# A change to a kernel

A Trainium2 kernel in raw Bass. Each change is traced through the code before it is run; then its result is given, and at the end why.

## The inputs

From the reference program:

~~~python
kernel_name = 'mk_rec_standalone_d1_rec_r8_3d0e9f'
_drawn_inputs = setup_inputs
def setup_inputs(seed: int=0):
    np.random.seed(seed)
    _w = jnp.asarray
    def _rec_inputs():
        import jax
        import jax.numpy as jnp
        _rk = jax.random.key(seed)
        r_inputs = -0.000520686 + 1.00062 * jax.random.normal(jax.random.fold_in(_rk, 1), (512, 256), jnp.float32)
        return r_inputs
    r_inputs = _rec_inputs()
    def _L0_rec_setup():
        import jax, jax.numpy as jnp
        import numpy as np
        NUM_FIELDS = 32
        EMBED_DIM = 64
        CIN_UNITS = [128, 128, 128]
        BATCH = 1024
        key = jax.random.key(seed)
        ks = jax.random.split(key, 9)
        inputs = jax.random.normal(ks[0], (BATCH, NUM_FIELDS * EMBED_DIM), dtype=jnp.float32)
        W1 = jax.random.normal(ks[1], (CIN_UNITS[0], NUM_FIELDS * NUM_FIELDS), dtype=jnp.float32) * 0.02
        b1 = jax.random.normal(ks[2], (CIN_UNITS[0],), dtype=jnp.float32) * 0.02
        W2 = jax.random.normal(ks[3], (CIN_UNITS[1], NUM_FIELDS * CIN_UNITS[0]), dtype=jnp.float32) * 0.02
        b2 = jax.random.normal(ks[4], (CIN_UNITS[1],), dtype=jnp.float32) * 0.02
        W3 = jax.random.normal(ks[5], (CIN_UNITS[2], NUM_FIELDS * CIN_UNITS[1]), dtype=jnp.float32) * 0.02
        b3 = jax.random.normal(ks[6], (CIN_UNITS[2],), dtype=jnp.float32) * 0.02
        fc_W = jax.random.normal(ks[7], (1, sum(CIN_UNITS)), dtype=jnp.float32) * 0.02
        fc_b = jax.random.normal(ks[8], (1,), dtype=jnp.float32) * 0.02
        return {'inputs': inputs, 'W1': W1, 'b1': b1, 'W2': W2, 'b2': b2, 'W3': W3, 'b3': b3, 'fc_W': fc_W, 'fc_b': fc_b}
    _L0_rec_all = _L0_rec_setup()
    _L0_rec_in = {k: v for k, v in _L0_rec_all.items() if k in ('W1', 'b1', 'W2', 'b2', 'W3', 'b3', 'fc_W', 'fc_b')}
    del _L0_rec_all
    return {'r_inputs': r_inputs, 'L0_rec_W1': _L0_rec_in['W1'], 'L0_rec_b1': _L0_rec_in['b1'], 'L0_rec_W2': _L0_rec_in['W2'], 'L0_rec_b2': _L0_rec_in['b2'], 'L0_rec_W3': _L0_rec_in['W3'], 'L0_rec_b3': _L0_rec_in['b3'], 'L0_rec_fc_W': _L0_rec_in['fc_W'], 'L0_rec_fc_b': _L0_rec_in['fc_b']}
def setup_inputs(seed=0):
    import zlib
    import numpy as np
    out = dict(_drawn_inputs(seed))
    spreads = {}
    factors = {}
    for name, (base, spread) in spreads.items():
        noise = np.random.default_rng([zlib.crc32(name.encode()), seed]).standard_normal(out[name].shape)
        drawn = base * np.exp(spread * noise) if base else spread * noise
        out[name] = jnp.asarray(drawn.astype(out[name].dtype))
    for name, factor in factors.items():
        out[name] = (out[name] * factor).astype(out[name].dtype)
    return out
~~~

## The kernel

This version passes the check below.

~~~python
from contextlib import ExitStack
import concourse.bass as bass
from concourse import mybir
P = 128
B = 64
H = 32
D = 64
M = 128
COLS = B * D
N = 512
CHUNKS = COLS // N
J = 4
TILES = 4
HALF = H // 2
HALVES = 2
PER_HALF = TILES // HALVES
PAIRED = 4
EVEN, LIN = TILES, TILES + 2
W_PARTS, A_PARTS = TILES + 2, TILES + 3
TERM_HI, TERM_LO, TERM_HI2, TERMS = 0, 32, 64, 96
PICKED = 6
X_BUFS = 4
ROUNDS, FIELDS = 4, 4
EXT = H + HALF
FC2_COL = EXT - 1
V_COLS = 64
def cin_kernel(nc, x, xl, xr, w1, w2, w3, vecs, fc_b, out):
    f32 = mybir.dt.float32
    f32r = mybir.dt.float32r
    ALU = mybir.AluOpType
    ACT = mybir.ActivationFunctionType
    AX = mybir.AxisListType
    scratch = nc.dram_tensor("a_by_fields", (EXT * EXT, M), f32, kind="Internal").ap()
    ctx = ExitStack()
    with ctx:
        def sb(name, shape, dt=f32):
            return ctx.enter_context(nc.sbuf_tensor(name, shape, dt))
        def pb(name, shape):
            return ctx.enter_context(nc.psum_tensor(name, shape, f32))
        def sem(name):
            return ctx.enter_context(nc.semaphore(name))
        early = ExitStack()
        def early_sb(name, shape, dt=f32):
            return early.enter_context(nc.sbuf_tensor(name, shape, dt))
        per_chunk = 2 * TILES * N
        early_sb("features_of_chunks_0_to_3", [P, 4 * per_chunk])
        w3_sb = early_sb("w3_sb", [P, H, M])
        w2_sb = early_sb("w2_sb", [P, H * M])
        w1_sb = early_sb("w1_sb", [P, 2, W_PARTS, M])
        f1 = early_sb("f1", [P, A_PARTS, M])
        f2 = early_sb("f2", [P, W_PARTS, M])
        ident = early_sb("ident", [P, P])
        spread = early_sb("spread", [P, PAIRED, P], f32r)
        vt_sb = early_sb("vt_sb", [P, M])
        early_sb("rest_of_chunk_6", [P, per_chunk - (3 * W_PARTS + A_PARTS + 2 + PAIRED) * M])
        x16 = early_sb("x16", [P, 2, N])
        z16_hi = early_sb("z16_hi", [P, N], f32r)
        z16_lo = early_sb("z16_lo", [P, N], f32r)
        at_sb = early_sb("at_sb", [P, ROUNDS, N])
        early.close()
        blank = at_sb[:, 1, :].bitcast(mybir.dt.bfloat16)
        feat = sb("feat", [P, CHUNKS, 2, TILES, N], f32r)
        x1 = sb("x1", [P, CHUNKS, N])
        xs = sb("xs", [P, CHUNKS, N], f32r)
        zz = sb("zz", [TERMS, PAIRED, N], f32r)
        x_in = sb("x_in", [P, X_BUFS, N])
        r_in = sb("r_in", [P, 2, TILES, N])
        w1_hi = sb("w1_hi", [P, W_PARTS, M], f32r)
        w1_lo = sb("w1_lo", [P, TILES, M], f32r)
        a_hi = sb("a_hi", [P, A_PARTS, M], f32r)
        a_lo = sb("a_lo", [P, TILES, M], f32r)
        pick32 = sb("pick32", [P, EXT])
        pick = sb("pick", [P, TILES, P], f32r)
        window = sb("window", [P, 2 * H - 1])
        v_st = sb("v_st", [P, V_COLS])
        v_rep = sb("v_rep", [P, H, 4])
        vec = sb("vec", [P, 6])
        b23 = sb("b23", [P, 2])
        q_sb = sb("q_sb", [P, 1])
        ones = sb("ones", [P, 1])
        xsum = sb("xsum", [P, B])
        total = sb("total", [P, B])
        y_sb = sb("y_sb", [1, B])
        fcb_sb = sb("fcb_sb", [1, 1])
        z_ps = pb("z_ps", [P, 2, PER_HALF, N])
        x1_ps = [pb("x1_ps0", [P, N]), pb("x1_ps1", [P, N])]
        a_ps = pb("a_ps", [P, 2, N])
        vt_ps = a_ps[:, 0, 0:M]
        v_ps = a_ps[:, 1, 0:P]
        q_ps = a_ps[:, 1, N - 1:N]
        y_ps = x1_ps[0][0:1, 0:B]
        x_here = [sem(f"x_here{i}") for i in range(X_BUFS)]
        r_here = [sem(f"r_here{i}") for i in range(2)]
        vec_in, w1_in, x16_in, xp_in = sem("vec_in"), sem("w1_in"), sem("x16_in"), sem("xp_in")
        w3_in = [sem(f"w3_in{i}") for i in range(4)]
        w2_in = [sem(f"w2_in{i}") for i in range(ROUNDS)]
        zz_ready, zz_saved, w1_rest_in, out_done = sem("zz_ready"), sem("zz_saved"), sem("w1_rest_in"), sem("out_done")
        a_out, f_main_in, f_rest_in = sem("a_out"), sem("f_main_in"), sem("f_rest_in")
        xs_hi, xs_lo, picked = sem("xs_hi"), sem("xs_lo"), sem("picked")
        z_done, hi_done = sem("z_done"), sem("hi_done")
        lo_done = [sem("lo_done_a"), sem("lo_done_b")]
        z16_done, hi16_done, lo16_done, xsum_done = sem("z16_done"), sem("hi16_done"), sem("lo16_done"), sem("xsum_done")
        pick32_done, pick_done = sem("pick32_done"), sem("pick_done")
        ident_done, ones_done, window_done = sem("ident_done"), sem("ones_done"), sem("window_done")
        spread_done, blank_done = sem("spread_done"), sem("blank_done")
        zeros_done, fcb_in = sem("zeros_done"), sem("fcb_in")
        fc2_done, b23_done = sem("fc2_done"), sem("b23_done")
        w_sum, w_hi_done, w_lo_done = sem("w_sum"), sem("w_hi_done"), sem("w_lo_done")
        w_rest_sum = sem("w_rest_sum")
        f_sum, a_hi_done, a_lo_done = sem("f_sum"), sem("a_hi_done"), sem("a_lo_done")
        vt_ready, vt_saved, v_ready, v_saved = sem("vt_ready"), sem("vt_saved"), sem("v_ready"), sem("v_saved")
        q_ready, q_saved, a_ready, a_saved = sem("q_ready"), sem("q_saved"), sem("a_ready"), sem("a_saved")
        x1_ready, x1_saved = sem("x1_ready"), sem("x1_saved")
        b_ready, prod_done, acc_done = sem("b_ready"), sem("prod_done"), sem("acc_done")
        last_done = sem("last_done")
        total_done, y_ready, y_done = sem("total_done"), sem("y_ready"), sem("y_done")
        ZEROS, A_OUT, F_MAIN, F_REST = 4, 16 * 12, 16 * 2 * J, 16 * 5
        def of_half(half):
            return slice(half * PER_HALF, (half + 1) * PER_HALF)
        def count(c, half):
            return HALVES * c + half + 1
        def features_free(engine, c):
            if c == 4:
                engine.wait_ge(vt_ready, 1)
            if c == 5:
                engine.wait_ge(a_ready, ROUNDS)
            if c == 6:
                engine.wait_ge(a_lo_done, 2)
                engine.wait_ge(w_lo_done, 2)
                engine.wait_ge(v_ready, 1)
                engine.wait_ge(zz_ready, 2)
            if c == 7:
                engine.wait_ge(xsum_done, 4)
                engine.wait_ge(a_out, A_OUT)
        def field_bank(c, half):
            return z_ps[:, (c + half) % 2, :, :]
        def z_of(c, half):
            if half == 0:
                return field_bank(c, 0)
            if c < PICKED:
                return r_in[:, 1, of_half(c % 2), :]
            return r_in[:, c % 2, of_half(1), :]
        block = ctx.enter_context(nc.Block())
        @block.sync
        def _(sp):
            def load_x(c):
                if c >= X_BUFS:
                    sp.wait_ge(z_done, count(c - X_BUFS, 1))
                    sp.wait_ge(xs_lo, c - X_BUFS + 1)
                sp.dma_start(x_in[:, c % X_BUFS, :], xl[:, c * N:(c + 1) * N]).then_inc(x_here[c % X_BUFS], 16)
            def load_right(c):
                if c % 2 == 0:
                    sp.wait_ge(spread_done, 3)
                else:
                    sp.wait_ge(hi_done, count(PICKED - 1, 1))
                    sp.wait_ge(lo_done[1], PICKED)
                sp.dma_start(r_in[:, c % 2, :, :], xr[c]).then_inc(r_here[c % 2], 16)
            def load_w3(i):
                part = slice(i * 2 * M, (i + 1) * 2 * M)
                sp.dma_start(w3_sb[:, :, :].rearrange("q (g i) o -> q g (i o)", g=4)[:, :, part],
                             w3.rearrange("q (g io) -> q g io", g=4)[:, :, part]).then_inc(w3_in[i], 16)
            def load_w2(t):
                part = slice(t * N, (t + 1) * N)
                sp.dma_start(w2_sb[:, :].rearrange("o (g n) -> o g n", g=2)[:, :, part],
                             w2.rearrange("o (g n) -> o g n", g=2)[:, :, part]).then_inc(w2_in[t], 16)
            def store_a(rows, g, t, left):
                sp.dma_start(bass.AP(scratch.tensor, (left + FIELDS * t) * M, [[EXT * M, rows], [1, FIELDS * M]]),
                             at_sb[64 * g:64 * g + rows, t, :]).then_inc(a_out, 16)
            load_x(0)
            sp.dma_start(w1_sb[:, :, 0:TILES, :], w1[:, :, 0:TILES, :]).then_inc(w1_in, 16)
            load_x(1)
            load_w3(0)
            load_w3(1)
            load_x(2)
            load_w3(2)
            load_w3(3)
            load_x(3)
            load_w2(0)
            load_w2(1)
            load_x(4)
            load_w2(2)
            load_w2(3)
            sp.dma_start(w1_sb[:, :, EVEN:, :], w1[:, :, EVEN:, :]).then_inc(w1_rest_in, 16)
            load_x(5)
            load_x(6)
            for t in range(ROUNDS):
                sp.wait_ge(a_saved, t + 1)
                store_a(EXT, 0, t, 0)
                store_a(EXT, 1, t, HALF)
                store_a(H, 0, t, H)
            sp.wait_ge(zeros_done, ZEROS)
            sp.wait_ge(a_out, A_OUT)
            for j in range(J):
                sp.dma_start(f1[H * j:H * j + H, 0:TILES, :], bass.AP(
                    scratch.tensor, EXT * TILES * j * M, [[(EXT + 1) * M, H], [EXT * M, TILES], [1, M]])).then_inc(f_main_in, 16)
            for e in range(2):
                for f, first in ((f1, HALF * EXT), (f2, HALF)):
                    sp.dma_start(f[e:TERMS:2, EVEN + e, :], bass.AP(
                        scratch.tensor, first * M, [[0, 3], [(EXT + 1) * M, HALF], [1, M]])).then_inc(f_rest_in, 16)
            sp.dma_start(f1[0:TERMS, LIN, :], bass.AP(
                scratch.tensor, FC2_COL * EXT * M, [[0, 3], [M, H], [1, M]])).then_inc(f_rest_in, 16)
            load_right(PICKED)
            sp.wait_ge(lo16_done, 1)
            sp.dma_start(x16[:, :, :].rearrange("p g n -> p (g n)"),
                         x.rearrange("h (c n) -> (h c) n", c=4)).then_inc(xp_in, 16)
            load_x(7)
            load_right(PICKED + 1)
            sp.dma_start(fcb_sb[:, :], fc_b).then_inc(fcb_in, 16)
            sp.wait_ge(y_done, 1)
            sp.dma_start(out, y_sb[:, :]).then_inc(out_done, 16)
            sp.wait_ge(out_done, 16)
        @block.gpsimd
        def _(pool):
            def split_x(c):
                pool.wait_ge(x_here[c % X_BUFS], 16 * (c // X_BUFS + 1))
                pool.wait_ge(xs_hi, c + 1)
                rows = slice(TERM_LO, TERM_LO + H)
                nc.gpsimd.tensor_tensor(xs[rows, c, :], x_in[rows, c % X_BUFS, :], xs[rows, c, :].bitcast(f32),
                                        ALU.subtract).then_inc(xs_lo, 1)
            def lo(c):
                features_free(pool, c)
                pool.wait_ge(hi_done, count(c, 1))
                nc.gpsimd.tensor_tensor(feat[:, c, 1, of_half(1), :], z_of(c, 1),
                                        feat[:, c, 0, of_half(1), :].bitcast(f32), ALU.subtract).then_inc(lo_done[1], 1)
            def gather(c):
                pool.wait_ge(prod_done, c + 1)
                if c > 1:
                    pool.wait_ge(acc_done, c - 1)
                nc.gpsimd.tensor_tensor(x1[:, 0, :], x1[:, 0, :], x1[:, c, :], ALU.add).then_inc(acc_done, 1)
            nc.gpsimd.memset(pick32[:, :], 0.0).then_inc(pick32_done, 1)
            for i, base in enumerate((0, H, -H)):
                pool.wait_ge(pick32_done, i + 1)
                nc.gpsimd.affine_select(out=pick32[0:2 * H, :], in_=pick32[0:2 * H, :], compare_op=ALU.not_equal,
                                        fill=1.0, base=base, pattern=[[-1, EXT]],
                                        channel_multiplier=1).then_inc(pick32_done, 1)
            nc.gpsimd.memset(r_in[:, 0, 0, :], 0.0).then_inc(spread_done, 1)
            nc.gpsimd.memset(window[:, :], 0.0).then_inc(zeros_done, 1)
            nc.gpsimd.memset(v_st[:, :], 0.0).then_inc(zeros_done, 1)
            nc.gpsimd.memset(f1[:, EVEN:LIN, :], 0.0).then_inc(zeros_done, 1)
            nc.gpsimd.memset(f2[:, :, :], 0.0).then_inc(zeros_done, 1)
            nc.gpsimd.memset(ones[:, :], 1.0).then_inc(ones_done, 1)
            nc.gpsimd.memset(ident[:, :], 0.0).then_inc(ident_done, 1)
            pool.wait_ge(ident_done, 1)
            nc.gpsimd.affine_select(out=ident[:, :], in_=ident[:, :], compare_op=ALU.not_equal, fill=1.0,
                                    base=0, pattern=[[-1, P]], channel_multiplier=1).then_inc(ident_done, 1)
            pool.wait_ge(spread_done, 1)
            spread32 = r_in[:, 0, 0, :].rearrange("p (t i h) -> p t i h", t=PAIRED, i=4)
            twice = spread32[:, :, 0:3:2, :]
            nc.gpsimd.affine_select(out=twice, in_=twice, compare_op=ALU.not_equal, fill=1.0, base=0,
                                    pattern=[[-1, PAIRED], [0, 2], [-PAIRED, H]],
                                    channel_multiplier=1).then_inc(spread_done, 1)
            pool.wait_ge(spread_done, 2)
            nc.gpsimd.tensor_copy(spread[:, :, :].rearrange("p t c -> p (t c)"), r_in[:, 0, 0, :]).then_inc(spread_done, 1)
            pool.wait_ge(vec_in, 16)
            pool.wait_ge(zeros_done, 2)
            nc.gpsimd.tensor_copy(window[:, H - 1:H], vec[:, 5:6]).then_inc(window_done, 1)
            nc.gpsimd.tensor_copy(v_st[:, FC2_COL:FC2_COL + 1], vec[:, 4:5]).then_inc(fc2_done, 1)
            nc.gpsimd.tensor_scalar(b23[:, :], vec[:, 1:3], float(D), 0.0, ALU.mult, ALU.add).then_inc(b23_done, 1)
            pool.wait_ge(w1_in, 16)
            nc.gpsimd.tensor_tensor(w1_sb[:, 0, 0:TILES, :], w1_sb[:, 0, 0:TILES, :], w1_sb[:, 1, 0:TILES, :],
                                    ALU.add).then_inc(w_sum, 1)
            pool.wait_ge(hi16_done, 1)
            pool.wait_ge(w_sum, 1)
            nc.gpsimd.tensor_tensor(z16_lo[:, :], x16[:, 0, :], z16_hi[:, :].bitcast(f32),
                                    ALU.subtract).then_inc(lo16_done, 1)
            pool.wait_ge(lo16_done, 1)
            pool.wait_ge(xs_lo, 1)
            split_x(1)
            pool.wait_ge(xs_lo, 2)
            split_x(2)
            pool.wait_ge(xs_lo, 3)
            lo(0)
            pool.wait_ge(lo_done[1], 1)
            split_x(3)
            pool.wait_ge(xs_lo, 4)
            lo(1)
            pool.wait_ge(lo_done[1], 2)
            split_x(4)
            pool.wait_ge(xs_lo, 5)
            lo(2)
            pool.wait_ge(lo_done[1], 3)
            split_x(5)
            pool.wait_ge(xs_lo, 6)
            lo(3)
            lo(4)
            lo(5)
            pool.wait_ge(lo_done[1], 6)
            split_x(6)
            pool.wait_ge(xp_in, 16)
            pool.wait_ge(xs_lo, 7)
            xp = x16[:, :, :].rearrange("p g (d b) -> p (g d) b", b=B)
            left, steps = D // 8, 0
            while left:
                if steps:
                    pool.wait_ge(xsum_done, steps)
                dst = xp[:, 0:left, :] if left > 1 else xsum[:, :].rearrange("p (n b) -> p n b", n=1)
                nc.gpsimd.tensor_tensor(dst, xp[:, 0:left, :], xp[:, left:2 * left, :],
                                        ALU.add).then_inc(xsum_done, 1)
                left, steps = left // 2, steps + 1
            lo(6)
            pool.wait_ge(xsum_done, 4)
            pool.wait_ge(lo_done[1], 7)
            split_x(7)
            pool.wait_ge(xs_lo, CHUNKS)
            lo(7)
            for c in range(1, CHUNKS - 1):
                gather(c)
        @block.scalar
        def _(act):
            def copy(dst, src):
                return nc.scalar.activation(dst, src, ACT.Copy)
            def split_x(c):
                act.wait_ge(x_here[c % X_BUFS], 16 * (c // X_BUFS + 1))
                copy(xs[:, c, :], x_in[:, c % X_BUFS, :]).then_inc(xs_hi, 1)
            def hi(c, half):
                if half == 0:
                    features_free(act, c)
                act.wait_ge(z_done, count(c, half))
                copy(feat[:, c, 0, of_half(half), :], z_of(c, half)).then_inc(hi_done, 1)
            def save_x1(c):
                act.wait_ge(x1_ready, c + 1)
                nc.scalar.activation(x1[:, c, :], x1_ps[c % 2][:, :], ACT.Identity,
                                     bias=vec[:, 0:1]).then_inc(x1_saved, 1)
            def save_a(t):
                act.wait_ge(a_ready, t + 1)
                copy(at_sb[:, t, :], a_ps[:, t % 2, :]).then_inc(a_saved, 1)
            def save_zz(i):
                act.wait_ge(zz_ready, i + 1)
                copy(zz[:, 2 * i:2 * i + 2, :], a_ps[0:TERMS, :, :]).then_inc(zz_saved, 1)
            act.dma_start(x16[:, :, :], bass.AP(x.tensor, 0, [[N, P], [HALF * COLS, 2], [1, N]])).then_inc(x16_in, 16)
            act.dma_start(vec[:, :], vecs).then_inc(vec_in, 16)
            act.wait_ge(pick32_done, 4)
            shifted = bass.AP(pick32[:, :].tensor, 0, [list(pick32[:, :].ap[0]), [1, TILES], [TILES, J], [1, H]])
            copy(pick[:, :, :].rearrange("p k (j h) -> p k j h", j=J), shifted).then_inc(pick_done, 1)
            split_x(0)
            act.wait_ge(z16_done, 1)
            copy(z16_hi[:, :], x16[:, 0, :]).then_inc(hi16_done, 1)
            split_x(1)
            act.wait_ge(w_sum, 1)
            copy(w1_hi[:, 0:TILES, :], w1_sb[:, 0, 0:TILES, :]).then_inc(w_hi_done, 1)
            hi(0, 0)
            hi(0, 1)
            save_zz(0)
            split_x(2)
            hi(1, 0)
            hi(1, 1)
            split_x(3)
            act.wait_ge(vt_ready, 1)
            copy(vt_sb[:, :], vt_ps).then_inc(vt_saved, 1)
            act.wait_ge(v_ready, 1)
            act.wait_ge(zeros_done, 2)
            v_by_field = v_ps.rearrange("o (g c) -> o g c", g=4)[:, :, 0:8]
            copy(v_st[:, 0:H].rearrange("o (g c) -> o g c", g=4), v_by_field).then_inc(v_saved, 1)
            copy(v_st[:, H:H + 8], v_by_field[:, 0, :]).then_inc(v_saved, 1)
            copy(v_st[:, H + 8:H + 15], v_by_field[:, 1, 0:7]).then_inc(v_saved, 1)
            hi(2, 0)
            split_x(4)
            hi(2, 1)
            save_a(0)
            save_a(1)
            hi(3, 0)
            act.wait_ge(w_rest_sum, 1)
            copy(w1_hi[:, EVEN:, :], w1_sb[:, 0, EVEN:, :]).then_inc(w_hi_done, 1)
            split_x(5)
            save_a(2)
            save_a(3)
            hi(3, 1)
            hi(4, 0)
            act.wait_ge(vec_in, 16)
            save_x1(0)
            hi(4, 1)
            save_x1(1)
            save_zz(1)
            act.wait_ge(zeros_done, ZEROS)
            act.wait_ge(a_out, A_OUT)
            for j in range(J):
                k = 1 if j == 0 else 0
                act.dma_start(f2[H * j:H * j + H, k:TILES, :], bass.AP(
                    scratch.tensor, (TILES * j + k) * M, [[(EXT + 1) * M, H], [1, (TILES - k) * M]])).then_inc(f_main_in, 16)
            hi(5, 0)
            hi(5, 1)
            act.wait_ge(v_saved, 1)
            copy(v_rep[:, :, :], v_st[:, 0:H].rearrange("o (h r) -> o h r", r=1).to_broadcast(
                [P, H, 4])).then_inc(v_saved, 1)
            save_x1(2)
            act.wait_ge(f_sum, 1)
            copy(a_hi[:, 0:TILES, :], f1[:, 0:TILES, :]).then_inc(a_hi_done, 1)
            save_x1(3)
            act.wait_ge(f_sum, 2)
            copy(a_hi[0:TERMS, TILES:, :], f1[0:TERMS, TILES:, :]).then_inc(a_hi_done, 1)
            split_x(6)
            save_x1(4)
            act.wait_ge(q_ready, 1)
            copy(q_sb[:, :], q_ps).then_inc(q_saved, 1)
            hi(6, 0)
            hi(6, 1)
            split_x(7)
            hi(7, 0)
            hi(7, 1)
            save_x1(5)
            save_x1(6)
            save_x1(7)
        @block.vector
        def _(dve):
            def mult(c, half):
                tiles = of_half(half)
                dve.wait_ge(x_here[c % X_BUFS], 16 * (c // X_BUFS + 1))
                if c < PICKED:
                    dve.wait_ge(picked, count(c, half))
                    right = field_bank(c, half)
                    if half == 1 and c >= 2:
                        dve.wait_ge(hi_done, count(c - 2, 1))
                        dve.wait_ge(lo_done[1], c - 1)
                else:
                    dve.wait_ge(r_here[c % 2], 16)
                    right = r_in[:, c % 2, tiles, :]
                    if half == 0:
                        dve.wait_ge(z_done, count(c - 1, 1))
                        dve.wait_ge(lo_done[0], c - 1)
                left = x_in[:, c % X_BUFS, :].rearrange("p (k n) -> p k n", k=1).to_broadcast([P, PER_HALF, N])
                nc.vector.tensor_tensor(z_of(c, half), left, right, ALU.mult).then_inc(z_done, 1)
            def lo(c):
                features_free(dve, c)
                dve.wait_ge(z_done, count(c, 0))
                dve.wait_ge(hi_done, count(c, 0))
                nc.vector.tensor_tensor(feat[:, c, 1, of_half(0), :], z_of(c, 0),
                                        feat[:, c, 0, of_half(0), :].bitcast(f32), ALU.subtract).then_inc(lo_done[0], 1)
            def chunk(c):
                mult(c, 0)
                mult(c, 1)
                lo(c)
            def main_lo(whole, main_hi, main_lo, done):
                nc.vector.tensor_tensor(main_lo[:, :, :], whole[:, 0:TILES, :], main_hi[:, 0:TILES, :].bitcast(f32),
                                        ALU.subtract).then_inc(done, 1)
            def rest_lo(whole, main_hi, done):
                rows = slice(TERM_HI2, TERMS)
                nc.vector.tensor_tensor(main_hi[rows, EVEN:, :], whole[rows, EVEN:, :],
                                        main_hi[rows, EVEN:, :].bitcast(f32), ALU.subtract).then_inc(done, 1)
            def rest_sum():
                dve.wait_ge(w1_rest_in, 16)
                nc.vector.tensor_tensor(w1_sb[:, 0, EVEN:, :], w1_sb[:, 0, EVEN:, :], w1_sb[:, 1, EVEN:, :],
                                        ALU.add).then_inc(w_rest_sum, 1)
            def product(c):
                dve.wait_ge(x1_saved, c + 1)
                dve.wait_ge(b_ready, c + 1)
                nc.vector.scalar_tensor_tensor(out=x1[:, c, :], in0=a_ps[:, c % 2, :], scalar=vec[:, 3:4],
                                               in1=x1[:, c, :], op0=ALU.add, op1=ALU.mult).then_inc(prod_done, 1)
            nc.vector.memset(blank[:, 0:N], 0.0).then_inc(blank_done, 1)
            dve.wait_ge(x_here[0], 16)
            dve.wait_ge(xs_hi, 1)
            rows = slice(TERM_LO, TERM_LO + H)
            nc.vector.tensor_tensor(xs[rows, 0, :], x_in[rows, 0, :], xs[rows, 0, :].bitcast(f32),
                                    ALU.subtract).then_inc(xs_lo, 1)
            dve.wait_ge(x16_in, 16)
            nc.vector.tensor_tensor(x16[:, 0, :], x16[:, 0, :], x16[:, 1, :], ALU.mult).then_inc(z16_done, 1)
            mult(0, 0)
            mult(0, 1)
            lo(0)
            dve.wait_ge(w_hi_done, 1)
            main_lo(w1_sb[:, 0, :, :], w1_hi, w1_lo, w_lo_done)
            chunk(1)
            chunk(2)
            mult(3, 0)
            rest_sum()
            mult(3, 1)
            lo(3)
            dve.wait_ge(w_hi_done, 2)
            rest_lo(w1_sb[:, 0, :, :], w1_hi, w_lo_done)
            chunk(4)
            chunk(5)
            dve.wait_ge(f_main_in, F_MAIN)
            nc.vector.tensor_tensor(f1[:, 0:TILES, :], f1[:, 0:TILES, :], f2[:, 0:TILES, :], ALU.add).then_inc(f_sum, 1)
            dve.wait_ge(f_rest_in, F_REST)
            nc.vector.tensor_tensor(f1[0:TERMS, EVEN:LIN, :], f1[0:TERMS, EVEN:LIN, :], f2[0:TERMS, EVEN:, :],
                                    ALU.add).then_inc(f_sum, 1)
            dve.wait_ge(f_sum, 1)
            dve.wait_ge(a_hi_done, 1)
            main_lo(f1, a_hi, a_lo, a_lo_done)
            dve.wait_ge(f_sum, 2)
            dve.wait_ge(a_hi_done, 2)
            rest_lo(f1, a_hi, a_lo_done)
            chunk(6)
            product(0)
            product(1)
            chunk(7)
            for c in range(2, CHUNKS - 1):
                product(c)
            dve.wait_ge(acc_done, CHUNKS - 2)
            nc.vector.tensor_reduce(total[:, :], x1[:, 0, :].rearrange("p (d b) -> p b d", b=B),
                                    axis=AX.X, op=ALU.add).then_inc(total_done, 1)
            dve.wait_ge(x1_saved, CHUNKS)
            dve.wait_ge(b_ready, CHUNKS)
            for half in range(HALVES):
                cols = slice(half * N // 2, (half + 1) * N // 2)
                nc.vector.scalar_tensor_tensor(out=x1[:, CHUNKS - 1, cols], in0=a_ps[:, (CHUNKS - 1) % 2, cols],
                                               scalar=vec[:, 3:4], in1=x1[:, CHUNKS - 1, cols], op0=ALU.add,
                                               op1=ALU.mult).then_inc(last_done, 1)
            dve.wait_ge(y_ready, 1)
            dve.wait_ge(fcb_in, 16)
            nc.vector.tensor_scalar(y_sb[:, :], y_ps, fcb_sb[:, 0:1], 0.0, ALU.add, ALU.add).then_inc(y_done, 1)
        @block.tensor
        def _(pe):
            def keep_clock(times):
                for _ in range(times):
                    nc.tensor.matmul(x1_ps[1][:, :], blank[:, 0:M], blank[:, 0:N], start=True, stop=True)
            def pick_right(c, half):
                pe.wait_ge(xs_lo, c + 1)
                if c >= 1 and half == 0:
                    pe.wait_ge(z_done, count(c - 1, 1))
                if c >= 1 and half == 1:
                    pe.wait_ge(lo_done[0], c)
                for k in range(PER_HALF):
                    last = nc.tensor.matmul(field_bank(c, half)[:, k, :], pick[:, half * PER_HALF + k, :], xs[:, c, :],
                                            start=True, stop=True)
                last.then_inc(picked, 1)
            def terms(bank, c, half, weights, part, start=False):
                for k in range(half * PER_HALF, (half + 1) * PER_HALF):
                    nc.tensor.matmul(bank, weights[:, k, :], feat[:, c, part, k, :],
                                     start=(start and k == 0), stop=False)
            def x1_main(c, half):
                if c >= 2 and half == 0:
                    pe.wait_ge(x1_saved, c - 1)
                pe.wait_ge(w_hi_done, 1)
                pe.wait_ge(hi_done, count(c, half))
                terms(x1_ps[c % 2][:, :], c, half, w1_hi, 0, start=(half == 0))
            def x1_low_weights(c, half):
                pe.wait_ge(hi_done, count(c, half))
                pe.wait_ge(w_lo_done, 1)
                terms(x1_ps[c % 2][:, :], c, half, w1_lo, 0)
            def x1_hi(c, half):
                x1_main(c, half)
                x1_low_weights(c, half)
            def x1_lo(c, half):
                pe.wait_ge(lo_done[half], c + 1)
                terms(x1_ps[c % 2][:, :], c, half, w1_hi, 1)
            def x1_tail(c):
                pe.wait_ge(zz_saved, c % PAIRED // 2 + 1)
                pe.wait_ge(w_hi_done, 2)
                pe.wait_ge(w_lo_done, 2)
                nc.tensor.matmul(x1_ps[c % 2][:, :], w1_hi[0:TERMS, EVEN + c // PAIRED, :], zz[:, c % PAIRED, :],
                                 start=False, stop=True).then_inc(x1_ready, 1)
            def x1_product(c):
                for half in range(HALVES):
                    x1_hi(c, half)
                    x1_lo(c, half)
                x1_tail(c)
            def a_product(c):
                bank = a_ps[:, c % 2, :]
                if c >= 2:
                    pe.wait_ge(prod_done, c - 1)
                if c == 1:
                    pe.wait_ge(q_saved, 1)
                pe.wait_ge(a_hi_done, 1)
                for half in range(HALVES):
                    pe.wait_ge(hi_done, count(c, half))
                    pe.wait_ge(lo_done[half], c + 1)
                    terms(bank, c, half, a_hi, 0, start=(half == 0))
                    terms(bank, c, half, a_hi, 1)
                pe.wait_ge(a_lo_done, 1)
                for half in range(HALVES):
                    terms(bank, c, half, a_lo, 0)
                pe.wait_ge(xs_lo, c + 1)
                pe.wait_ge(a_lo_done, 2)
                nc.tensor.matmul(bank, a_hi[0:TERMS, LIN, :], xs[0:TERMS, c, :], start=False, stop=False)
                nc.tensor.matmul(bank, a_hi[0:TERMS, EVEN + c // PAIRED, :], zz[:, c % PAIRED, :],
                                 start=False, stop=True).then_inc(b_ready, 1)
            def v_part(n):
                if n == 0:
                    pe.wait_ge(window_done, 1)
                    pe.wait_ge(zz_saved, 1)
                pe.wait_ge(w3_in[n], 16)
                for i in range(2 * n, 2 * n + 2):
                    for g in range(4):
                        last = nc.tensor.matmul(vt_ps[32 * g:32 * g + 32, :], window[:, H - 1 - i:2 * H - 1 - i],
                                                w3_sb[:, 8 * g + i, :], start=(i == 0), stop=(i == 7))
                if n == 3:
                    last.then_inc(vt_ready, 1)
            def spread16(i):
                if i == 0:
                    pe.wait_ge(spread_done, 3)
                    pe.wait_ge(lo16_done, 1)
                else:
                    pe.wait_ge(a_saved, ROUNDS)
                for t in range(2):
                    rows = a_ps[0:TERMS, t, :]
                    nc.tensor.matmul(rows, spread[:, 2 * i + t, 0:TERMS], z16_hi[:, :], start=True, stop=False)
                    last = nc.tensor.matmul(rows, spread[:, 2 * i + t, H:H + TERMS], z16_lo[:, :], start=False, stop=True)
                last.then_inc(zz_ready, 1)
            def a_round(t):
                pe.wait_ge(w2_in[t], 16)
                if t == 0:
                    pe.wait_ge(v_saved, 3)
                    pe.wait_ge(fc2_done, 1)
                if t >= 2:
                    pe.wait_ge(a_saved, t - 1)
                for g in range(2):
                    first = HALF * M * g + N * t
                    last = nc.tensor.matmul(a_ps[64 * g:64 * g + 64, t % 2, :], v_st[:, :],
                                            w2_sb[:, first:first + N], start=True, stop=True)
                last.then_inc(a_ready, 1)
            pe.wait_ge(blank_done, 1)
            keep_clock(11)
            pe.wait_ge(pick_done, 1)
            pick_right(0, 0)
            pick_right(0, 1)
            keep_clock(6)
            spread16(0)
            x1_main(0, 0)
            pick_right(1, 0)
            pick_right(1, 1)
            x1_main(0, 1)
            x1_lo(0, 0)
            x1_low_weights(0, 0)
            x1_low_weights(0, 1)
            v_part(0)
            v_part(1)
            v_part(2)
            pick_right(2, 0)
            pick_right(2, 1)
            v_part(3)
            pe.wait_ge(ident_done, 2)
            pe.wait_ge(vt_saved, 1)
            nc.tensor.transpose(v_ps, vt_sb[:, :], ident[:, :]).then_inc(v_ready, 1)
            x1_lo(0, 1)
            pick_right(3, 0)
            a_round(0)
            a_round(1)
            x1_hi(1, 0)
            pick_right(3, 1)
            a_round(2)
            a_round(3)
            pick_right(4, 0)
            x1_lo(1, 0)
            pick_right(4, 1)
            x1_hi(1, 1)
            x1_lo(1, 1)
            x1_tail(0)
            x1_tail(1)
            spread16(1)
            pick_right(5, 0)
            x1_hi(2, 0)
            x1_lo(2, 0)
            pick_right(5, 1)
            x1_hi(2, 1)
            x1_lo(2, 1)
            x1_tail(2)
            x1_product(3)
            x1_product(4)
            pe.wait_ge(v_saved, 4)
            pe.wait_ge(zz_saved, 2)
            nc.tensor.matmul(q_ps, v_rep[:, :, :].rearrange("p h r -> p (h r)"), vec[:, 1:2],
                             start=True, stop=True).then_inc(q_ready, 1)
            a_product(0)
            a_product(1)
            x1_product(5)
            a_product(2)
            x1_product(6)
            a_product(3)
            x1_product(7)
            for c in range(4, CHUNKS - 1):
                a_product(c)
            pe.wait_ge(x1_saved, CHUNKS - 1)
            pe.wait_ge(b23_done, 1)
            pe.wait_ge(xsum_done, 4)
            for i in range(2):
                fc = bass.AP(vec[:, :].tensor, 4 + i, [list(vec[:, :].ap[0]), [0, B]])
                nc.tensor.matmul(y_ps, b23[:, i:i + 1], fc, start=(i == 0), stop=False)
            nc.tensor.matmul(y_ps, q_sb[:, :], xsum[:, :], start=False, stop=False)
            a_product(CHUNKS - 1)
            pe.wait_ge(ones_done, 1)
            pe.wait_ge(total_done, 1)
            nc.tensor.matmul(y_ps, ones[:, :], total[:, :], start=False, stop=False)
            for d in range(N // B):
                if d % (N // B // HALVES) == 0:
                    pe.wait_ge(last_done, d // (N // B // HALVES) + 1)
                last = nc.tensor.matmul(y_ps, ones[:, :], x1[:, CHUNKS - 1, d * B:(d + 1) * B],
                                        start=False, stop=(d == N // B - 1))
            last.then_inc(y_ready, 1)
def fields():
    left = [[h for j in range(J) for h in range(H)] for k in range(TILES)]
    right = [[(h + TILES * j + k) % H for j in range(J) for h in range(H)] for k in range(TILES)]
    for e in range(2):
        rows = [p // 2 % HALF if p < TERMS and p % 2 == e else None for p in range(P)]
        left.append(rows)
        right.append([None if h is None else h + HALF for h in rows])
    return left, right
def kernel(**inputs):
    import numpy as np
    import concourse.bacc as bacc
    from concourse import mybir as _mybir
    from concourse.bass_utils import run_bass_kernel_spmd
    x = np.ascontiguousarray(np.asarray(inputs["r_inputs"]).reshape(B, H, D).transpose(1, 2, 0).reshape(H, COLS))
    left, right = fields()
    w1_in = np.asarray(inputs["L0_rec_W1"]).reshape(M, H, H)
    w1 = np.zeros((P, 2, W_PARTS, M), np.float32)
    for k in range(W_PARTS):
        for p in range(P):
            if left[k][p] is not None:
                w1[p, 0, k] = w1_in[:, left[k][p], right[k][p]]
                if left[k][p] != right[k][p]:
                    w1[p, 1, k] = w1_in[:, right[k][p], left[k][p]]
    vectors = [inputs["L0_rec_b1"], inputs["L0_rec_b2"], inputs["L0_rec_b3"]]
    vectors += list(np.asarray(inputs["L0_rec_fc_W"]).reshape(3, M))
    arrays = {
        "x": x,
        "xl": np.ascontiguousarray(x[left[0]]),
        "xr": np.ascontiguousarray(x[np.array(right[:TILES])].reshape(TILES, P, CHUNKS, N).transpose(2, 1, 0, 3)),
        "w1": w1,
        "w2": np.ascontiguousarray(inputs["L0_rec_W2"]),
        "w3": np.ascontiguousarray(inputs["L0_rec_W3"]),
        "vecs": np.ascontiguousarray(np.stack([np.asarray(v) for v in vectors], axis=1)),
        "fc_b": np.ascontiguousarray(np.asarray(inputs["L0_rec_fc_b"]).reshape(1, 1)),
    }
    nc = bacc.Bacc("TRN2", target_bir_lowering=False, num_devices=1)
    args = [nc.dram_tensor(n, a.shape, _mybir.dt.from_np(a.dtype), kind="ExternalInput").ap()
            for n, a in arrays.items()]
    args.append(nc.dram_tensor("y", (1, B), _mybir.dt.float32, kind="ExternalOutput").ap())
    cin_kernel(nc, *args)
    r = run_bass_kernel_spmd(nc, [arrays], core_ids=[0])
    return r.results[0]["y"].reshape(B, 1)
~~~

## The check

Each version is built for the chip and then run in the instruction-level simulator with its race detector on. The run must end, and the outputs must be finite and agree with the reference within bounds. A version can fail by a data race, a semaphore race, a deadlock, NaN or inf, wrong values, a read of memory that it has not written, or a refusal by the build. The simulator fills memory that was never written with NaN and refuses most reads of bytes that still belong to an earlier tile.

## Change 1, to the kernel above

~~~diff
--- before.py
+++ after.py
@@ -170,17 +170,18 @@
             sp.dma_start(w1_sb[:, :, 0:TILES, :], w1[:, :, 0:TILES, :]).then_inc(w1_in, 16)
             load_x(1)
             load_w3(0)
+            load_x(2)
             load_w3(1)
-            load_x(2)
+            sp.dma_start(x16[:, :, :], bass.AP(x.tensor, 0, [[N, P], [HALF * COLS, 2], [1, N]])).then_inc(x16_in, 16)
+            load_x(3)
             load_w3(2)
             load_w3(3)
-            load_x(3)
+            sp.dma_start(w1_sb[:, :, EVEN:, :], w1[:, :, EVEN:, :]).then_inc(w1_rest_in, 16)
             load_w2(0)
+            load_x(4)
             load_w2(1)
-            load_x(4)
             load_w2(2)
             load_w2(3)
-            sp.dma_start(w1_sb[:, :, EVEN:, :], w1[:, :, EVEN:, :]).then_inc(w1_rest_in, 16)
             load_x(5)
             load_x(6)
             for t in range(ROUNDS):
@@ -239,10 +240,6 @@
             nc.gpsimd.memset(f1[:, EVEN:LIN, :], 0.0).then_inc(zeros_done, 1)
             nc.gpsimd.memset(f2[:, :, :], 0.0).then_inc(zeros_done, 1)
             nc.gpsimd.memset(ones[:, :], 1.0).then_inc(ones_done, 1)
-            nc.gpsimd.memset(ident[:, :], 0.0).then_inc(ident_done, 1)
-            pool.wait_ge(ident_done, 1)
-            nc.gpsimd.affine_select(out=ident[:, :], in_=ident[:, :], compare_op=ALU.not_equal, fill=1.0,
-                                    base=0, pattern=[[-1, P]], channel_multiplier=1).then_inc(ident_done, 1)
             pool.wait_ge(spread_done, 1)
             spread32 = r_in[:, 0, 0, :].rearrange("p (t i h) -> p t i h", t=PAIRED, i=4)
             twice = spread32[:, :, 0:3:2, :]
@@ -251,33 +248,34 @@
                                     channel_multiplier=1).then_inc(spread_done, 1)
             pool.wait_ge(spread_done, 2)
             nc.gpsimd.tensor_copy(spread[:, :, :].rearrange("p t c -> p (t c)"), r_in[:, 0, 0, :]).then_inc(spread_done, 1)
+            pool.wait_ge(w1_in, 16)
+            nc.gpsimd.tensor_tensor(w1_sb[:, 0, 0:TILES, :], w1_sb[:, 0, 0:TILES, :], w1_sb[:, 1, 0:TILES, :],
+                                    ALU.add).then_inc(w_sum, 1)
+            pool.wait_ge(w_sum, 1)
+            split_x(1)
             pool.wait_ge(vec_in, 16)
             pool.wait_ge(zeros_done, 2)
             nc.gpsimd.tensor_copy(window[:, H - 1:H], vec[:, 5:6]).then_inc(window_done, 1)
             nc.gpsimd.tensor_copy(v_st[:, FC2_COL:FC2_COL + 1], vec[:, 4:5]).then_inc(fc2_done, 1)
-            nc.gpsimd.tensor_scalar(b23[:, :], vec[:, 1:3], float(D), 0.0, ALU.mult, ALU.add).then_inc(b23_done, 1)
-            pool.wait_ge(w1_in, 16)
-            nc.gpsimd.tensor_tensor(w1_sb[:, 0, 0:TILES, :], w1_sb[:, 0, 0:TILES, :], w1_sb[:, 1, 0:TILES, :],
-                                    ALU.add).then_inc(w_sum, 1)
-            pool.wait_ge(hi16_done, 1)
-            pool.wait_ge(w_sum, 1)
-            nc.gpsimd.tensor_tensor(z16_lo[:, :], x16[:, 0, :], z16_hi[:, :].bitcast(f32),
-                                    ALU.subtract).then_inc(lo16_done, 1)
-            pool.wait_ge(lo16_done, 1)
-            pool.wait_ge(xs_lo, 1)
-            split_x(1)
+            nc.gpsimd.memset(ident[:, :], 0.0).then_inc(ident_done, 1)
+            pool.wait_ge(ident_done, 1)
+            nc.gpsimd.affine_select(out=ident[:, :], in_=ident[:, :], compare_op=ALU.not_equal, fill=1.0,
+                                    base=0, pattern=[[-1, P]], channel_multiplier=1).then_inc(ident_done, 1)
+            lo(0)
             pool.wait_ge(xs_lo, 2)
             split_x(2)
             pool.wait_ge(xs_lo, 3)
-            lo(0)
+            split_x(3)
             pool.wait_ge(lo_done[1], 1)
-            split_x(3)
+            lo(1)
+            pool.wait_ge(hi16_done, 1)
+            nc.gpsimd.tensor_tensor(z16_lo[:, :], x16[:, 0, :], z16_hi[:, :].bitcast(f32),
+                                    ALU.subtract).then_inc(lo16_done, 1)
             pool.wait_ge(xs_lo, 4)
-            lo(1)
+            split_x(4)
             pool.wait_ge(lo_done[1], 2)
-            split_x(4)
+            lo(2)
             pool.wait_ge(xs_lo, 5)
-            lo(2)
             pool.wait_ge(lo_done[1], 3)
             split_x(5)
             pool.wait_ge(xs_lo, 6)
@@ -286,6 +284,7 @@
             lo(5)
             pool.wait_ge(lo_done[1], 6)
             split_x(6)
+            nc.gpsimd.tensor_scalar(b23[:, :], vec[:, 1:3], float(D), 0.0, ALU.mult, ALU.add).then_inc(b23_done, 1)
             pool.wait_ge(xp_in, 16)
             pool.wait_ge(xs_lo, 7)
             xp = x16[:, :, :].rearrange("p g (d b) -> p (g d) b", b=B)
@@ -327,48 +326,47 @@
             def save_zz(i):
                 act.wait_ge(zz_ready, i + 1)
                 copy(zz[:, 2 * i:2 * i + 2, :], a_ps[0:TERMS, :, :]).then_inc(zz_saved, 1)
-            act.dma_start(x16[:, :, :], bass.AP(x.tensor, 0, [[N, P], [HALF * COLS, 2], [1, N]])).then_inc(x16_in, 16)
             act.dma_start(vec[:, :], vecs).then_inc(vec_in, 16)
             act.wait_ge(pick32_done, 4)
             shifted = bass.AP(pick32[:, :].tensor, 0, [list(pick32[:, :].ap[0]), [1, TILES], [TILES, J], [1, H]])
             copy(pick[:, :, :].rearrange("p k (j h) -> p k j h", j=J), shifted).then_inc(pick_done, 1)
             split_x(0)
-            act.wait_ge(z16_done, 1)
-            copy(z16_hi[:, :], x16[:, 0, :]).then_inc(hi16_done, 1)
             split_x(1)
             act.wait_ge(w_sum, 1)
             copy(w1_hi[:, 0:TILES, :], w1_sb[:, 0, 0:TILES, :]).then_inc(w_hi_done, 1)
             hi(0, 0)
             hi(0, 1)
-            save_zz(0)
             split_x(2)
             hi(1, 0)
+            split_x(3)
             hi(1, 1)
-            split_x(3)
+            act.wait_ge(z16_done, 1)
+            copy(z16_hi[:, :], x16[:, 0, :]).then_inc(hi16_done, 1)
             act.wait_ge(vt_ready, 1)
             copy(vt_sb[:, :], vt_ps).then_inc(vt_saved, 1)
+            hi(2, 0)
+            split_x(4)
+            hi(2, 1)
             act.wait_ge(v_ready, 1)
             act.wait_ge(zeros_done, 2)
             v_by_field = v_ps.rearrange("o (g c) -> o g c", g=4)[:, :, 0:8]
             copy(v_st[:, 0:H].rearrange("o (g c) -> o g c", g=4), v_by_field).then_inc(v_saved, 1)
             copy(v_st[:, H:H + 8], v_by_field[:, 0, :]).then_inc(v_saved, 1)
             copy(v_st[:, H + 8:H + 15], v_by_field[:, 1, 0:7]).then_inc(v_saved, 1)
-            hi(2, 0)
-            split_x(4)
-            hi(2, 1)
-            save_a(0)
-            save_a(1)
+            save_zz(0)
             hi(3, 0)
             act.wait_ge(w_rest_sum, 1)
             copy(w1_hi[:, EVEN:, :], w1_sb[:, 0, EVEN:, :]).then_inc(w_hi_done, 1)
+            hi(3, 1)
+            save_a(0)
             split_x(5)
+            save_a(1)
+            hi(4, 0)
             save_a(2)
             save_a(3)
-            hi(3, 1)
-            hi(4, 0)
+            hi(4, 1)
             act.wait_ge(vec_in, 16)
             save_x1(0)
-            hi(4, 1)
             save_x1(1)
             save_zz(1)
             act.wait_ge(zeros_done, ZEROS)
@@ -377,6 +375,7 @@
                 k = 1 if j == 0 else 0
                 act.dma_start(f2[H * j:H * j + H, k:TILES, :], bass.AP(
                     scratch.tensor, (TILES * j + k) * M, [[(EXT + 1) * M, H], [1, (TILES - k) * M]])).then_inc(f_main_in, 16)
+            save_zz(1)
             hi(5, 0)
             hi(5, 1)
             act.wait_ge(v_saved, 1)
@@ -451,14 +450,14 @@
             rows = slice(TERM_LO, TERM_LO + H)
             nc.vector.tensor_tensor(xs[rows, 0, :], x_in[rows, 0, :], xs[rows, 0, :].bitcast(f32),
                                     ALU.subtract).then_inc(xs_lo, 1)
-            dve.wait_ge(x16_in, 16)
-            nc.vector.tensor_tensor(x16[:, 0, :], x16[:, 0, :], x16[:, 1, :], ALU.mult).then_inc(z16_done, 1)
             mult(0, 0)
             mult(0, 1)
             lo(0)
             dve.wait_ge(w_hi_done, 1)
             main_lo(w1_sb[:, 0, :, :], w1_hi, w1_lo, w_lo_done)
             chunk(1)
+            dve.wait_ge(x16_in, 16)
+            nc.vector.tensor_tensor(x16[:, 0, :], x16[:, 0, :], x16[:, 1, :], ALU.mult).then_inc(z16_done, 1)
             chunk(2)
             mult(3, 0)
             rest_sum()
@@ -567,7 +566,6 @@
             def v_part(n):
                 if n == 0:
                     pe.wait_ge(window_done, 1)
-                    pe.wait_ge(zz_saved, 1)
                 pe.wait_ge(w3_in[n], 16)
                 for i in range(2 * n, 2 * n + 2):
                     for g in range(4):
@@ -579,6 +577,7 @@
                 if i == 0:
                     pe.wait_ge(spread_done, 3)
                     pe.wait_ge(lo16_done, 1)
+                    pe.wait_ge(v_saved, 3)
                 else:
                     pe.wait_ge(a_saved, ROUNDS)
                 for t in range(2):
@@ -589,7 +588,7 @@
             def a_round(t):
                 pe.wait_ge(w2_in[t], 16)
                 if t == 0:
-                    pe.wait_ge(v_saved, 3)
+                    pe.wait_ge(zz_saved, 1)
                     pe.wait_ge(fc2_done, 1)
                 if t >= 2:
                     pe.wait_ge(a_saved, t - 1)
@@ -603,41 +602,41 @@
             pe.wait_ge(pick_done, 1)
             pick_right(0, 0)
             pick_right(0, 1)
-            keep_clock(6)
-            spread16(0)
+            keep_clock(8)
             x1_main(0, 0)
             pick_right(1, 0)
+            x1_main(0, 1)
             pick_right(1, 1)
-            x1_main(0, 1)
             x1_lo(0, 0)
+            v_part(0)
+            v_part(1)
             x1_low_weights(0, 0)
             x1_low_weights(0, 1)
-            v_part(0)
-            v_part(1)
+            x1_lo(0, 1)
+            pick_right(2, 0)
             v_part(2)
-            pick_right(2, 0)
+            v_part(3)
             pick_right(2, 1)
-            v_part(3)
+            x1_hi(1, 0)
+            x1_hi(1, 1)
             pe.wait_ge(ident_done, 2)
             pe.wait_ge(vt_saved, 1)
             nc.tensor.transpose(v_ps, vt_sb[:, :], ident[:, :]).then_inc(v_ready, 1)
-            x1_lo(0, 1)
+            x1_lo(1, 0)
             pick_right(3, 0)
+            spread16(0)
+            x1_lo(1, 1)
+            pick_right(3, 1)
             a_round(0)
             a_round(1)
-            x1_hi(1, 0)
-            pick_right(3, 1)
+            pick_right(4, 0)
+            pick_right(4, 1)
             a_round(2)
             a_round(3)
-            pick_right(4, 0)
-            x1_lo(1, 0)
-            pick_right(4, 1)
-            x1_hi(1, 1)
-            x1_lo(1, 1)
             x1_tail(0)
             x1_tail(1)
+            pick_right(5, 0)
             spread16(1)
-            pick_right(5, 0)
             x1_hi(2, 0)
             x1_lo(2, 0)
             pick_right(5, 1)
@@ -646,15 +645,15 @@
             x1_tail(2)
             x1_product(3)
             x1_product(4)
+            x1_product(5)
             pe.wait_ge(v_saved, 4)
             pe.wait_ge(zz_saved, 2)
             nc.tensor.matmul(q_ps, v_rep[:, :, :].rearrange("p h r -> p (h r)"), vec[:, 1:2],
                              start=True, stop=True).then_inc(q_ready, 1)
             a_product(0)
             a_product(1)
-            x1_product(5)
+            x1_product(6)
             a_product(2)
-            x1_product(6)
             a_product(3)
             x1_product(7)
             for c in range(4, CHUNKS - 1):
~~~

### Trace

1. The diff, in order.
- SP: reorders loads of x, w3, w2 and the w1 rest; the `x16` load moves here from the ACT queue (`x16_in`).
- Pool: `ident` moves later; the w1 sum and `split_x(1)` move earlier; `z16_lo` moves after `lo(1)`; `pool.wait_ge(xs_lo, 1)` goes; `b23` moves later.
- ACT: `z16_hi` and `save_zz(0)` move later; the `save_a` calls shift; `save_zz(1)` gains a second call.
- DVE: the `x16` product moves after `chunk(1)`.
- PE: `v_part(0)` loses its `zz_saved` wait; `spread16(0)` gains `v_saved, 3`; `a_round(0)` waits `zz_saved, 1`; the product order changes.

2. SP loads. `load_x(2)` and `load_x(3)` have no wait, since c < 4. `load_x(4)` waits `z_done` 2 and `xs_lo` 1; everything placed before it is unconditional. `x16` goes to its own buffer with `x16_in` 16, waited by DVE. No cycle starts here.

3. Does `xs_lo` still count chunks in order? It has two incrementing engines. DVE does chunk 0: waits `x_here[0]` 16 and `xs_hi` 1, writes `xs[32:64, 0, :]`, `.then_inc(xs_lo, 1)`. Pool does chunks 1 to 7. The old Pool code waited `xs_lo, 1` before `split_x(1)`, so the second increment followed the first. Now Pool runs `wait_ge(w1_in, 16)`, the w1 sum, `wait_ge(w_sum, 1)`, then `split_x(1)`, whose waits are `x_here[1]` 16 and `xs_hi` 2.
`xs_hi` 2 comes from ACT's `split_x(1)`, which follows `split_x(0)`; ACT waits on nothing of DVE there, since its `z16_done` wait has also moved down. `w1_in` and `x_here[1]` are plain loads. So no chain leads from DVE's increment to Pool's.

4. Who consumes the value 1? `pick_right(0, 0)` does `pe.wait_ge(xs_lo, 1)`, then reads `xs[:, 0, :]` on all partitions. Pool's increment for chunk 1 can satisfy it while DVE's write of rows 32 to 63 is outstanding. `load_x(4)` waits `xs_lo, 1` as well. Pool's later `xs_lo, 2` needs both increments, so it comes too late. The wait can be met by either engine's increment: a semaphore race, near the kernel's start.

5. a_ps reuse. `vt_ps` is bank 0 and `v_ps` bank 1. `v_part` now comes first; the transpose waits `vt_saved`; ACT's three copies raise `v_saved` to 3; `spread16(0)` waits 3 before writing both banks; `a_round(0)` waits `zz_saved, 1`. This chain closes.

6. Is there a cycle around the moved z16? DVE `chunk(1)` leads to z16, ACT `z16_hi` follows `hi(1, 1)`, and Pool `z16_lo` follows `lo(1)`. ACT then waits `vt_ready`: PE reaches `v_part(3)` after `pick_right(2, 0)`, which needs `xs_lo` 3 (Pool `split_x(2)`, before z16) and `z_done` 4. ACT `hi(2, 1)` needs `picked` 6, and `pick_right(2, 1)` precedes the transpose on PE. `spread16(0)` needs `xs_lo` 4 earlier through `pick_right(3, 0)`; Pool `split_x(3)` supplies it before its z16 wait. No cycle.

7. Later rounds. `save_a(0)` follows `hi(3, 1)`, whose `z_done` 8 needs `pick_right(3, 1)`, which is before `a_round(0)`. `save_a(2)` needs `a_round(2)`, after `pick_right(4, 1)`, which needs `lo_done[0]` 4 from DVE `lo(3)`. `spread16(1)` follows `pick_right(5, 0)`, needing `xs_lo` 6; ACT `split_x(5)` precedes `save_a(1)`. This closes.

8. Second `save_zz(1)`. It waits `zz_ready` 2, already true, and rewrites `zz[:, 2:4, :]`, raising `zz_saved` to 3. `x1_tail(2)` waits `zz_saved` 2, met by the first call, and reads `zz[:, 2, :]`. ACT waits only `a_out` and `zeros_done` between the calls, neither of which follows that matmul. The write and the read are unordered: a data race, although the values are the same. The overwriting of `a_ps` is guarded: the q matmul waits `v_saved, 4`, whose ACT copy comes after the second save, and the Trainium skill states that ACT's queue is strict FIFO.

9. `ident`: `ident_done` 2 still precedes the transpose. `b23` is waited through `b23_done`. Both close.

10. Two faults stand. The unordered `xs_lo` increments are met first, at the first wait of `pick_right(0, 0)`; the duplicate `zz` write comes much later. Both lack an ordering on every schedule. The forecast is a semaphore race on `xs_lo`, with a data race as the nearest alternative.

Verdict before the run: it fails with a semaphore race (chance of passing: 3 in 100).

### Result

The version failed with a semaphore race.

~~~text
SemaphoreRace: Pool (I-149) increments semaphore 126:xs_lo from 1 to 2 and is not ordered after PE (I-523)'s wait for it >= 1, which can be met by DVE (I-366) (incremented it to 1) and also by this update: on hardware the wait may pass after either.
~~~

## Trying a fix

Steps 3 and 4 found this: I-149 is Pool's split_x(1) raising xs_lo from 1 to 2, I-366 DVE's chunk 0 subtract, I-523 PE's wait in pick_right(0, 0). Pool must again wait for 1 first. Step 8's second save_zz(1) goes too.

~~~diff
--- before.py
+++ after.py
@@ -253,4 +253,5 @@
                                     ALU.add).then_inc(w_sum, 1)
             pool.wait_ge(w_sum, 1)
+            pool.wait_ge(xs_lo, 1)
             split_x(1)
             pool.wait_ge(vec_in, 16)
@@ -376,5 +377,4 @@
                 act.dma_start(f2[H * j:H * j + H, k:TILES, :], bass.AP(
                     scratch.tensor, (TILES * j + k) * M, [[(EXT + 1) * M, H], [1, (TILES - k) * M]])).then_inc(f_main_in, 16)
-            save_zz(1)
             hi(5, 0)
             hi(5, 1)
~~~

Pool's increment to 2 now follows the DVE increment that the wait for 1 counts. DVE reaches that increment after x_here[0] and xs_hi 1 alone, so no cycle arises. One save_zz(1) still brings zz_saved to 2, the largest count awaited. The remaining risk is a second ordering lost among the many moved Pool and PE instructions; the recounted waits close, so a pass is likely. Chance of passing: 85 in 100.

The patched version failed with a data race.

~~~text
RaceCondition: Serialization hazard (Pool instruction with Q7 core 0 reading SBUF partitions 32-47 then Pool instruction with Q7 core 2 reading SBUF partitions 32-47): the earlier instruction is Pool instruction #19 and engine Pool is only synchronized with Pool instructions through #18 when the current instruction issues; two Q7 cores both reading, or both writing, the same 16 SBUF partitions at the same time can corrupt data and hang the Pool engine (seen on trn2 hardware). Make the Pool engine wait for the earlier instruction's completion before it issues the current one.
Earlier instruction:
I-150 :  PL TensorTensor wait:S[xs_hi]>=2 out=[dt.float32r@xs_set+131584:[[4096, 32], [1, 512]]] in=[dt.float32@x_in_set+66048:[[2048, 32], [1, 512]], dt.float32@xs_set+131584:[[4096, 32], [1, 512]]] op=AluOpType.subtract  update:S[xs_lo]++1
Current instruction:
[cut]
~~~

### A second try, on top of the first

The semaphore race is gone; a second fault that it hid shows. I-150 is split_x(1), Pool instruction #19; from start partition 32, core 0 reads partitions 32-47. The next Pool work is likely the window copy, whose instruction is cut: it starts at partition 0, so core 2 reads them. Pool is synchronized only through #18. Change 1 put that copy behind split_x(1) without a wait. The same slip recurs at lo(0) to split_x(2), split_x(3) to lo(1), z16_lo to split_x(4), split_x(4) to lo(2), and split_x(6) to b23. Each switch of start partition needs the preceding instruction's count: xs_lo 2, lo_done[1] 1, xs_lo 4, lo16_done 1, xs_lo 5, xs_lo 7. The other switches already have theirs. Waits keep the change's order of work.

~~~diff
--- before.py
+++ after.py
@@ -255,4 +255,5 @@
             pool.wait_ge(xs_lo, 1)
             split_x(1)
+            pool.wait_ge(xs_lo, 2)
             pool.wait_ge(vec_in, 16)
             pool.wait_ge(zeros_done, 2)
@@ -264,18 +265,18 @@
                                     base=0, pattern=[[-1, P]], channel_multiplier=1).then_inc(ident_done, 1)
             lo(0)
-            pool.wait_ge(xs_lo, 2)
+            pool.wait_ge(lo_done[1], 1)
             split_x(2)
             pool.wait_ge(xs_lo, 3)
             split_x(3)
-            pool.wait_ge(lo_done[1], 1)
+            pool.wait_ge(xs_lo, 4)
             lo(1)
             pool.wait_ge(hi16_done, 1)
             nc.gpsimd.tensor_tensor(z16_lo[:, :], x16[:, 0, :], z16_hi[:, :].bitcast(f32),
                                     ALU.subtract).then_inc(lo16_done, 1)
-            pool.wait_ge(xs_lo, 4)
+            pool.wait_ge(lo16_done, 1)
+            pool.wait_ge(lo_done[1], 2)
             split_x(4)
-            pool.wait_ge(lo_done[1], 2)
+            pool.wait_ge(xs_lo, 5)
             lo(2)
-            pool.wait_ge(xs_lo, 5)
             pool.wait_ge(lo_done[1], 3)
             split_x(5)
@@ -286,4 +287,5 @@
             pool.wait_ge(lo_done[1], 6)
             split_x(6)
+            pool.wait_ge(xs_lo, 7)
             nc.gpsimd.tensor_scalar(b23[:, :], vec[:, 1:3], float(D), 0.0, ALU.mult, ALU.add).then_inc(b23_done, 1)
             pool.wait_ge(xp_in, 16)
~~~

Every Pool switch between start partitions 0 and 32 now waits for the last instruction before it. Each awaited count is raised by Pool work already issued, plus DVE's first xs_lo increment, which Pool has already awaited, so no cycle can form. No count is raised anew. The remaining risk is a third fault elsewhere in the reordered PE and ACT streams, though their waits recount cleanly. Chance of passing: 87 in 100.

The patched version passed the check.

The pass confirms that the patched order is accepted; it was not run on a chip. The patch cures both reported faults and gives up the overlap of Q7 cores at the start-partition switches, plus the second `save_zz(1)`. The second try inferred the window copy from a left-out line; no run names it. The moved `lo_done[1]` 2 wait is redundant after `lo16_done` 1, and so is the later `xs_lo` 7. No hunk was tested alone.

## Why change 1 failed

The message of the first run names an increment that is not ordered after PE's wait and could also meet it. An increment that a wait did not count is safe when it is ordered after the wait, and also when it is ordered after the increments that the wait did count. Before the change, Pool's own wait for 1 gave the second ordering.

The second run gives another rule, marked there as seen on trn2 hardware. Two Q7 cores must not both read, or both write, the same 16 SBUF partitions at once, even at different bytes. A switch of start partition changes which core serves them. Before the change, Pool waited for its preceding work at each such switch.

On a chip, if Pool's increment came first, PE could read rows 32 to 63 of chunk 0 before or during the subtraction and compute wrong values. How often Pool would come first was not measured. By the second message, the core overlap can corrupt data and hang the Pool engine.

The trace in hindsight. Steps 3 and 4 decided the first result. Pool's start-partition switches were not examined: step 3 follows Pool into `split_x(1)` but not to the work behind it. Step 9 is wrong to say of `b23` that it closes: `b23_done` orders its consumer, but nothing orders the `b23` instruction after `split_x(6)`, which starts at partition 32. Step 10's "Two faults stand" is false too, since the unguarded switches are a third. The first try's "the recounted waits close" missed them as well.

The fault of step 8 was never reported, because the first try removed the second `save_zz(1)` before any run could reach it. By the code it stands: the rewrite of `zz[:, 2:4, :]` has no order against `x1_tail(2)`, which waits for `zz_saved` no further than 2. The pass of the patched version agrees with steps 5 to 7, which found no fault in the chains they follow, though the patch also changes Pool's waits there.

To carry over. When a change moves or drops waits around a semaphore that two engines increment, check for each waited value that every increment it does not count is still ordered after the wait, or after the increments that it does count. When it reorders Pool work, check also each switch of start partition that lets a different Q7 core read, or write, 16 partitions that an earlier Pool instruction also reads, or writes: Pool must have waited for that earlier instruction's completion, even where the two share no bytes.
